# A change to a kernel

A Trainium2 kernel in Tile for eight cores. Each change is traced through the code before it is run; then its result is given, and at the end why.

## The inputs

From the reference program:

~~~python
kernel_name = 'mk_conv_seq_d2_conv_nchw512_ab2378'
~~~

The reference program's inputs, by name, type and shape, before any split over the cores:

~~~text
x: bfloat16 [8, 512, 32, 32]
L0_conv_norm_w: bfloat16 [512]
L0_conv_norm_b: bfloat16 [512]
L0_conv_qkv_w: bfloat16 [1536, 512]
L0_conv_qkv_b: bfloat16 [1536]
L0_conv_proj_w: bfloat16 [512, 512]
L0_conv_proj_b: bfloat16 [512]
L1_conv_gn_w: bfloat16 [512]
L1_conv_gn_b: bfloat16 [512]
L1_conv_proj_w: bfloat16 [1536, 512]
L1_conv_proj_b: bfloat16 [1536]
L1_conv_out_w: bfloat16 [512, 512]
L1_conv_out_b: bfloat16 [512]
~~~

## The kernel

This version passes the check below.

~~~python
import contextlib
from concourse import mybir
from concourse.libnrt import PhysicalAddress, get_dma_mask_from_physical, logical_to_physical_core_id
from concourse.masks import make_identity
BF = mybir.dt.bfloat16
F32 = mybir.dt.float32
ALU = mybir.AluOpType
ACT = mybir.ActivationFunctionType
ET = mybir.EngineType
EPS = 1e-5
SCALE = 0.125
def input_shard_spec():
    return {"x": (("core_a", "core_b", "hbm"), None, None, None)}
def kernel(tc, ins, outs):
    nc = tc.nc
    PE, DVE, POOL, SCA, SP = nc.tensor, nc.vector, nc.gpsimd, nc.scalar, nc.sync
    x_in = ins["x"].rearrange("b (k p) h w -> p (b k) (h w)", p=128)
    out_v = outs[0].rearrange("r (k p) h w -> p r k (h w)", p=128)
    with contextlib.ExitStack() as stack:
        const = stack.enter_context(tc.sbuf_pool(name="const", bufs=1))
        wts = stack.enter_context(tc.sbuf_pool(name="wts", bufs=1))
        act = stack.enter_context(tc.sbuf_pool(name="act", bufs=1))
        pp = stack.enter_context(tc.sbuf_pool(name="pp", bufs=8))
        sm = stack.enter_context(tc.sbuf_pool(name="sm", bufs=3))
        psS = stack.enter_context(tc.psum_pool(name="psS", bufs=2))
        psO = stack.enter_context(tc.psum_pool(name="psO", bufs=1))
        psM = stack.enter_context(tc.psum_pool(name="psM", bufs=2))
        manual = stack.enter_context(contextlib.ExitStack())
        manual.enter_context(tc.manual_schedule(engines={ET.PE}))
        def m_tile():
            return psM.tile([128, 512], F32, name="ps_m", tag="m")
        obank = [psO.tile([128, 2, 256], F32, name=f"obank{i}") for i in range(2)]
        def s_tile():
            return psS.tile([128, 2, 512], F32, name="ps_s", tag="s")
        ident = const.tile([128, 128], BF, name="ident")
        make_identity(nc, ident[:])
        warm = const.tile([128, 1], F32, name="warm")
        DVE.memset(warm[:], 0.0)
        SCA.activation(warm[:], warm[:], ACT.Exp)
        xs = [act.tile([128, 1024], BF, name=f"xs{k}") for k in range(4)]
        for k in range(4):
            SP.dma_start(out=xs[k][:], in_=x_in[:, k, :])
        wn = {}
        def load_w(L, eng):
            wq = ins["L0_conv_qkv_w"] if L == 0 else ins["L1_conv_proj_w"]
            wp = ins["L0_conv_proj_w"] if L == 0 else ins["L1_conv_out_w"]
            t = wts.tile([128, 4, 4, 512], BF, name=f"wn{L}", tag="big")
            wn[L] = t
            for s in (1, 0, 2, 3):
                if s == 3:
                    eng.dma_start(out=t[:, s], in_=wp.rearrange("(t p) c -> p t c", p=128))
                elif L == 0:
                    eng.dma_start(out=t[:, s], in_=wq[s * 512:(s + 1) * 512].rearrange("(t p) c -> p t c", p=128))
                else:
                    v = wq.rearrange("(t two s d) c -> two s d t c", two=2, s=3, d=64)
                    for two in range(2):
                        eng.dma_start(out=t[two * 64:(two + 1) * 64, s], in_=v[two, s])
        vec = const.tile([48, 128], BF, name="vec")
        def rows(name):
            return ins[name].rearrange("(t p) -> t p", p=128)
        SCA.dma_start(out=vec[0:4], in_=rows("L0_conv_norm_w"))
        SCA.dma_start(out=vec[4:8], in_=rows("L0_conv_norm_b"))
        SCA.dma_start(out=vec[8:20], in_=rows("L0_conv_qkv_b"))
        SCA.dma_start(out=vec[20:24], in_=rows("L0_conv_proj_b"))
        load_w(0, SP)
        POOL.dma_start(out=vec[24:28], in_=rows("L1_conv_gn_w"))
        POOL.dma_start(out=vec[28:32], in_=rows("L1_conv_gn_b"))
        pb = ins["L1_conv_proj_b"].rearrange("(t two s d) -> s t two d", two=2, s=3, d=64)
        for s in range(3):
            POOL.dma_start(out=vec[32 + 4 * s:36 + 4 * s].rearrange("t (two d) -> t two d", two=2), in_=pb[s])
        POOL.dma_start(out=vec[44:48], in_=rows("L1_conv_out_b"))
        def group_matrix(name, val):
            g = const.tile([128, 128], F32, name=name)
            POOL.memset(g[:], val)
            gv = g[:].rearrange("p (g e) -> p g e", e=16)
            POOL.affine_select(out=gv, in_=gv, compare_op=ALU.is_ge, fill=0.0, base=0,
                               pattern=[[-16, 8], [0, 16]], channel_multiplier=1)
            POOL.affine_select(out=gv, in_=gv, compare_op=ALU.is_ge, fill=0.0, base=15,
                               pattern=[[16, 8], [0, 16]], channel_multiplier=-1)
            return g
        G = group_matrix("G", 1.0 / 16.0)
        G34 = group_matrix("G34", 0.75 / 16.0)
        GS = group_matrix("GS", 1.0 / 16384.0)
        ones = const.tile([128, 1], BF, name="ones")
        POOL.memset(ones[:], 1.0)
        mhalf = const.tile([128, 4], F32, name="mhalf")
        POOL.memset(mhalf[:], -0.5)
        WT = {}
        for L in range(2):
            for s in range(4):
                WT[L, s] = wts.tile([128, 4, 512], BF, name=f"WT{L}_{s}")
        def w_transpose(L, s, half, evac, big):
            if big:
                pv = s_tile()[:].rearrange("p a b -> p (a b)").bitcast(BF)[:, 0:1024]
            else:
                pv = m_tile()[:].bitcast(BF)
            pv = pv.rearrange("p (k t o) -> p k t o", k=4, t=2)
            for t in range(2):
                for k in range(4):
                    PE.transpose(pv[:, k, t, :], wn[L][:, s, 2 * half + t, k * 128:(k + 1) * 128], ident[:])
            dst = WT[L, s][:, :, half * 256:(half + 1) * 256]
            src = pv.rearrange("p k t o -> p k (t o)")
            if evac == "act":
                SCA.copy(out=dst, in_=src)
            else:
                DVE.tensor_copy(out=dst, in_=src)
        vecT = const.tile([128, 48], F32, name="vecT")
        vecB = const.tile([128, 48], BF, name="vecB")
        biasT, biasB, bprime = {}, {}, {}
        for L in range(2):
            biasT[L] = const.tile([128, 12], F32, name=f"biasT{L}")
            biasB[L] = const.tile([128, 4], BF, name=f"biasB{L}")
            bprime[L] = const.tile([128, 4], F32, name=f"bprime{L}")
        def bias_block(L, ss):
            vo = 24 * L
            ps = m_tile()
            for s in ss:
                for o in range(4):
                    for k in range(4):
                        PE.matmul(ps[:, s * 4 + o:s * 4 + o + 1], WT[L, s][:, k, o * 128:(o + 1) * 128],
                                  vecB[:, vo + 4 + k:vo + 5 + k], start=(k == 0), stop=(k == 3))
                sl = slice(s * 4, s * 4 + 4)
                DVE.tensor_tensor(out=biasT[L][:, sl], in0=ps[:, sl], in1=vecT[:, vo + 8 + s * 4:vo + 12 + s * 4], op=ALU.add)
                if s == 2:
                    DVE.tensor_copy(out=biasB[L][:], in_=biasT[L][:, 8:12])
        def bprime_block(L):
            ps = m_tile()
            for o in range(4):
                for k in range(4):
                    PE.matmul(ps[:, o:o + 1], WT[L, 3][:, k, o * 128:(o + 1) * 128], biasB[L][:, k:k + 1],
                              start=(k == 0), stop=(k == 3))
            DVE.tensor_tensor(out=bprime[L][:], in0=ps[:, 0:4], in1=vecT[:, 24 * L + 20:24 * L + 24], op=ALU.add)
        def gn_scale(L, ps):
            gs = sm.tile([128, 4, 2], F32, name=f"gs{L}", tag="gs", bufs=1)
            DVE.tensor_copy(out=gs[:], in_=ps)
            va = sm.tile([128, 4], F32, name=f"va{L}", tag="va", bufs=1)
            DVE.tensor_tensor(out=va[:], in0=gs[:, :, 0], in1=gs[:, :, 0], op=ALU.mult)
            DVE.scalar_tensor_tensor(out=va[:], in0=gs[:, :, 1], scalar=EPS, in1=va[:], op0=ALU.add, op1=ALU.subtract)
            rs = sm.tile([128, 4], F32, name=f"rs{L}", tag="rs", bufs=1)
            POOL.tensor_tensor(out=rs[:], in0=va[:], in1=mhalf[:], op=ALU.pow)
            a = sm.tile([128, 4], F32, name=f"ga{L}", tag="ga", bufs=1)
            DVE.tensor_tensor(out=a[:], in0=rs[:], in1=vecT[:, 24 * L:24 * L + 4], op=ALU.mult)
            return gs, a
        def gn_apply(L, src, gs, a):
            hs = [act.tile([128, 1024], BF, name=f"h{L}_{k}", tag=f"h{k}") for k in range(4)]
            for half in range(2):
                sl = slice(half * 512, half * 512 + 512)
                for k in range(4):
                    DVE.tensor_scalar(out=hs[k][:, sl], in0=src[k][:, sl], scalar1=gs[:, k, 0:1], scalar2=a[:, k:k + 1],
                                      op0=ALU.subtract, op1=ALU.mult)
            return hs
        y1 = [act.tile([128, 1024], BF, name=f"y1_{k}") for k in range(4)]
        sqj = act.tile([128, 1024], BF, name="sqj")
        mv = sm.tile([128, 4, 2], F32, name="mv", tag="mv", bufs=1)
        m2 = sm.tile([128, 4], F32, name="m2", tag="m2", bufs=1)
        for k in (0, 2, 3):
            st = sm.tile([128, 2, 6], F32, name=f"st{k}", tag=f"st{k}", bufs=1)
            for half in range(2):
                DVE.bn_stats(out=st[:, half, :], in_=xs[k][:, half * 512:(half + 1) * 512])
            DVE.bn_aggr(out=mv[:, k, :], in_=st[:].rearrange("p a b -> p (a b)"))
        SCA.activation(sqj[:], xs[1][:], ACT.Copy, scale=1.0 / 1024.0, accum_out=mv[:, 1, 0:1])
        SCA.activation(sqj[:], xs[1][:], ACT.Square, scale=1.0 / 32.0, accum_out=mv[:, 1, 1:2])
        DVE.tensor_tensor(out=m2[:], in0=mv[:, :, 0], in1=mv[:, :, 0], op=ALU.mult)
        DVE.memset(m2[:, 1:2], 0.0)
        ps = m_tile()
        pvec = ps[:].bitcast(BF)[:, 0:48]
        PE.transpose(pvec, vec[:], ident[0:48, 0:48])
        DVE.tensor_copy(out=vecT[:], in_=pvec)
        DVE.tensor_copy(out=vecB[:], in_=pvec)
        w_transpose(0, 1, 0, "act", True)
        psg = m_tile()
        psgv = psg[:, 0:8].rearrange("p (k c) -> p k c", c=2)
        PE.matmul(psgv, G[:], mv[:], start=True, stop=False, skip_group_check=True)
        PE.matmul(psgv[:, :, 1], G[:], m2[:], start=False, stop=True, skip_group_check=True)
        gs0, a0 = gn_scale(0, psgv)
        w_transpose(0, 0, 0, "act", True)
        w_transpose(0, 1, 1, "act", True)
        w_transpose(0, 0, 1, "act", True)
        bias_block(0, (1, 0))
        st1 = [sm.tile([128, 3, 6], F32, name=f"st1_{k}", tag=f"st1_{k}", bufs=1) for k in range(4)]
        lastsum = sm.tile([128, 4, 2], F32, name="lastsum", tag="lastsum", bufs=1)
        ps1 = {}
        def gn1_partial():
            mv1 = sm.tile([128, 4, 2], F32, name="mv1", tag="mv1", bufs=1)
            for k in range(4):
                DVE.bn_aggr(out=mv1[:, k, :], in_=st1[k][:].rearrange("p a b -> p (a b)"))
            m21 = sm.tile([128, 4], F32, name="m21", tag="m21", bufs=1)
            DVE.tensor_tensor(out=m21[:], in0=mv1[:, :, 0], in1=mv1[:, :, 0], op=ALU.mult)
            DVE.tensor_tensor(out=mv1[:, :, 1], in0=m21[:], in1=mv1[:, :, 1], op=ALU.add)
            t = s_tile()
            ps1[0] = t[:, 0, 0:8].rearrange("p (k c) -> p k c", c=2)
            PE.matmul(ps1[0], G34[:], mv1[:], start=True, stop=False)
        def layer(L, h, order, plan, emit_out):
            vo = 24 * L
            qT = [act.tile([128, 1024], BF, name=f"qT{L}_{p}", tag=f"qT{p}") for p in range(4)]
            kT = [act.tile([128, 1024], BF, name=f"kT{L}_{p}", tag=f"kT{p}") for p in range(4)]
            V = {}
            for jp in range(4):
                for hh in range(2):
                    V[jp, hh] = act.tile([128, 2, 4, 64], BF, name=f"V{L}_{jp}_{hh}", tag=f"V{jp}_{hh}")
            def qk(s, p, half, eng="dve"):
                ps = m_tile()
                for k in range(4):
                    PE.matmul(ps[:], WT[L, s][:, k, p * 128:(p + 1) * 128], h[k][:, half * 512:(half + 1) * 512],
                              start=(k == 0), stop=(k == 3))
                dst = (qT if s == 0 else kT)[p][:, half * 512:(half + 1) * 512]
                bias = biasT[L][:, s * 4 + p:s * 4 + p + 1]
                if eng == "act":
                    SCA.activation(dst, ps[:], ACT.Identity, bias=bias)
                else:
                    DVE.tensor_scalar(out=dst, in0=ps[:], scalar1=bias, scalar2=None, op0=ALU.add)
            def vb(jp, hh):
                ps = m_tile()[:].rearrange("p (j c) -> p j c", j=2)
                for j2 in range(2):
                    jt = jp * 2 + j2
                    for k in range(4):
                        PE.matmul(ps[:, j2, :], h[k][:, jt * 128:(jt + 1) * 128], WT[L, 2][:, k, hh * 256:(hh + 1) * 256],
                                  start=(k == 0), stop=(k == 3))
                DVE.tensor_copy(out=V[jp, hh][:], in_=ps.rearrange("p j (h d) -> p j h d", d=64))
            OT = {}
            for iq in range(4):
                OT[iq] = act.tile([128, 4, 256], BF, name=f"OT{L}_{iq}", tag=f"OT{iq}")
            den = act.tile([128, 16, 4], F32, name=f"den{L}", tag=f"den{L}")
            def s_step(p, iq, jp):
                ps = s_tile()
                for j2 in range(2):
                    jt = jp * 2 + j2
                    for c in range(2):
                        for hd in range(2):
                            r = slice(hd * 64, hd * 64 + 64)
                            PE.matmul(ps[c * 64:c * 64 + 64, hd, j2 * 256:(j2 + 1) * 256],
                                      kT[p][r, jt * 128 + c * 64:jt * 128 + c * 64 + 64],
                                      qT[p][r, iq * 256:(iq + 1) * 256], start=True, stop=True)
                P = pp.tile([128, 2, 2, 256], BF, name="P", tag="P")
                SCA.activation(P[:].rearrange("p a b c -> p (a b c)"), ps[:].rearrange("p a b -> p (a b)"),
                               ACT.Exp, scale=SCALE)
                return P
            otiles, asum, tsum, rexp = {}, {}, {}, {}
            def fl(t):
                return t[:].rearrange("p a b c -> p (a b c)")
            def presum(u, jp, P, Pprev):
                last = (u == 15)
                if jp == 1:
                    a = sm.tile([128, 2, 2, 256], BF, name="a01", tag="a01", bufs=2)
                    (DVE if last else POOL).tensor_tensor(out=fl(a), in0=fl(Pprev), in1=fl(P), op=ALU.add)
                    asum[u] = a
                elif jp == 3:
                    b = sm.tile([128, 2, 2, 256], BF, name="a23", tag="a23", bufs=1)
                    DVE.tensor_tensor(out=fl(b), in0=fl(Pprev), in1=fl(P), op=ALU.add)
                    DVE.tensor_tensor(out=fl(asum[u]), in0=fl(asum[u]), in1=fl(b), op=ALU.add)
            def av_step(u, p, iq, jp, P):
                if jp == 0:
                    otiles[u] = (obank[0][:, u % 2, :], obank[1][:, u % 2, :])
                o = otiles[u]
                for j2 in range(2):
                    for half in range(2):
                        for hd in range(2):
                            hg = 2 * p + hd
                            r = slice(half * 64, half * 64 + 64)
                            PE.matmul(o[half][hd * 64:hd * 64 + 64], V[jp, hg // 4][r, j2, hg % 4, :],
                                      P[r, hd, j2, :], start=(jp == 0 and j2 == 0), stop=(jp == 3 and j2 == 1),
                                      skip_group_check=True)
                if jp == 3:
                    t = sm.tile([128, 256], F32, name="t", tag="t")
                    DVE.tensor_copy(out=t[:], in_=o[0])
                    DVE.tensor_tensor(out=t[:], in0=o[1], in1=t[:], op=ALU.add)
                    tsum[u] = t
            def den_block(u):
                ps = m_tile()
                a = asum.pop(u)
                for hd in range(2):
                    for it in range(2):
                        for j2 in range(2):
                            PE.matmul(ps[:, hd * 2 + it:hd * 2 + it + 1], a[:, hd, j2, it * 128:(it + 1) * 128], ones[:],
                                      start=(j2 == 0), stop=(j2 == 1))
                DVE.tensor_copy(out=den[:, u, :], in_=ps[:, 0:4])
                ri = sm.tile([128, 4], F32, name="ri", tag="ri")
                DVE.reciprocal(out=ri[:], in_=den[:, u, :])
                rb = sm.tile([128, 2, 2, 64], BF, name="rb", tag="rb")
                (DVE if u == 15 else POOL).tensor_copy(
                    out=rb[:], in_=ri[:].rearrange("p (h t) -> p t h", h=2).unsqueeze(3).broadcast_to([128, 2, 2, 64]))
                rexp[u] = rb
            def norm_block(u, p, iq):
                pv = m_tile()[:].bitcast(BF)[:, 0:256].rearrange("p (t c) -> p t c", t=2)
                rb = rexp.pop(u)
                for it in range(2):
                    PE.transpose(pv[:, it, :], rb[:, it].rearrange("p h d -> p (h d)"), ident[:])
                DVE.tensor_tensor(out=OT[iq][:, p, :], in0=pv.rearrange("p t c -> p (t c)"), in1=tsum.pop(u)[:], op=ALU.mult)
            def proj(iq, o2):
                ps = m_tile()[:].rearrange("p (o t) -> p o t", o=2)
                for oo in range(2):
                    o = o2 * 2 + oo
                    for k in range(4):
                        PE.matmul(ps[:, oo, :], WT[L, 3][:, k, o * 128:(o + 1) * 128], OT[iq][:, k, :],
                                  start=(k == 0), stop=(k == 3))
                for oo in range(2):
                    o = o2 * 2 + oo
                    emit_out(iq, o, ps[:, oo, :], bprime[L][:, o:o + 1])
            pend = {}
            def proj_begin(iq):
                ps = s_tile()[:].rearrange("p a (b t) -> p (a b) t", b=2)
                pend[iq] = ps
                for o in range(4):
                    for k in range(3):
                        PE.matmul(ps[:, o, :], WT[L, 3][:, k, o * 128:(o + 1) * 128], OT[iq][:, k, :],
                                  start=(k == 0 and o % 2 == 0), stop=False, skip_group_check=True)
            def proj_end(iq):
                ps = pend.pop(iq)
                for o in range(4):
                    PE.matmul(ps[:, o, :], WT[L, 3][:, 3, o * 128:(o + 1) * 128], OT[iq][:, 3, :], start=False,
                              stop=(o % 2 == 1), skip_group_check=True)
                for o in range(4):
                    emit_out(iq, o, ps[:, o, :], bprime[L][:, o:o + 1])
            env = dict(qk=qk, vb=vb, proj=proj, bprime=lambda: bprime_block(L), bias=lambda ss: bias_block(L, ss),
                       proj_begin=proj_begin, proj_end=proj_end)
            fill, tail = plan(env)
            qk(1, 0, 0)
            qk(0, 0, 0, "act")
            qk(1, 0, 1)
            qk(0, 0, 1, "act")
            steps = [(u, p, iq, jp) for u, (p, iq) in enumerate(order) for jp in range(4)]
            for u, (p, iq) in enumerate(order):
                if u < 15:
                    fill.setdefault(4 * u + 8, []).append(lambda u=u: den_block(u))
                    fill.setdefault(4 * u + 10, []).insert(0, lambda u=u, p=p, iq=iq: norm_block(u, p, iq))
            Ps = {}
            N = len(steps)
            for n in range(N + 4):
                if n < N:
                    u, p, iq, jp = steps[n]
                    Ps[n] = s_step(p, iq, jp)
                    presum(u, jp, Ps[n], Ps.get(n - 1))
                for f in fill.get(n, []):
                    f()
                if 0 <= n - 2 < N:
                    u, p, iq, jp = steps[n - 2]
                    av_step(u, p, iq, jp, Ps[n - 2])
            den_block(15)
            for f in tail[0]:
                f()
            norm_block(15, *order[15])
            for f in tail[1]:
                f()
        def mk(env, L):
            fill = {}
            def at(n, f, *a):
                fill.setdefault(n, []).append(lambda: f(*a))
            qk, vb = env["qk"], env["vb"]
            at(0, w_transpose, L, 2, 0, "act", False)
            at(0, vb, 0, 0)
            at(1, vb, 1, 0)
            at(2, w_transpose, L, 2, 1, "dve", False)
            at(2, vb, 2, 0)
            at(3, vb, 3, 0)
            at(4, env["bias"], (2,))
            for i, a in enumerate([(1, 1, 0), (0, 1, 0), (1, 1, 1), (0, 1, 1)]):
                at((6, 8, 10, 12)[i], qk, *a)
            for half in range(2):
                at(14 + 2 * half, w_transpose, L, 3, half, "dve", False)
            at(18, env["bprime"])
            seq = [(vb, 0, 1), (qk, 1, 2, 0), (qk, 0, 2, 0), (vb, 1, 1), (qk, 1, 2, 1), (vb, 2, 1), (vb, 3, 1), (qk, 0, 2, 1)]
            for i, (f, *a) in enumerate(seq):
                at((16, 18, 20, 22, 24, 26, 28, 30)[i], f, *a)
            for i, a in enumerate([(1, 3, 0), (0, 3, 0), (1, 3, 1), (0, 3, 1)]):
                at((32, 34, 36, 38)[i], qk, *a)
            for iq, n in ((0, 52), (1, 56)):
                at(n, env["proj"], iq, 0)
                at(n + 2, env["proj"], iq, 1)
            return fill, at
        order = [(0, i) for i in range(4)] + [(1, i) for i in range(4)] + \
                [(2, 0), (2, 1), (3, 0), (3, 1), (2, 2), (3, 2), (2, 3), (3, 3)]
        def out0(iq, o, ps, bias):
            sl = slice(iq * 256, (iq + 1) * 256)
            if iq < 3:
                DVE.scalar_tensor_tensor(out=y1[o][:, sl], in0=ps, scalar=bias, in1=xs[o][:, sl], op0=ALU.add, op1=ALU.add)
                DVE.bn_stats(out=st1[o][:, iq, :], in_=y1[o][:, sl])
            else:
                DVE.scalar_tensor_tensor(out=y1[o][:, sl], in0=ps, scalar=bias, in1=xs[o][:, sl], op0=ALU.add, op1=ALU.add,
                                         accum_out=lastsum[:, o, 0:1])
                SCA.activation(sqj[:, 0:256], y1[o][:, sl], ACT.Square, accum_out=lastsum[:, o, 1:2])
        def plan0(env):
            fill, at = mk(env, 0)
            at(20, lambda: load_w(1, SP))
            for i, (w, half) in enumerate([(1, 0), (1, 1), (0, 0), (0, 1)]):
                at((40, 42, 44, 46)[i], w_transpose, 1, w, half, "dve", False)
            at(64, env["proj"], 2, 0)
            at(64, env["proj"], 2, 1)
            tail = [[lambda: env["proj_begin"](3)], [lambda: env["proj_end"](3)]]
            return fill, tail
        h0 = gn_apply(0, xs, gs0, a0)
        layer(0, h0, order, plan0, out0)
        gn1_partial()
        PE.matmul(ps1[0], GS[:], lastsum[:], start=False, stop=True)
        gs1, a1 = gn_scale(1, ps1[0])
        bias_block(1, (1, 0))
        h1 = gn_apply(1, y1, gs1, a1)
        yo = [act.tile([128, 4, 256], BF, name=f"yo{iq}") for iq in range(4)]
        every = []
        for c in range(4):
            if c < 3:
                every.append(act.tile([128, 8, 1024], BF, name=f"every{c}"))
            else:
                every.append(wts.tile([128, 8, 1024], BF, name=f"every{c}", tag="big"))
        def out1(iq, o, ps, bias):
            DVE.scalar_tensor_tensor(out=yo[iq][:, o, :], in0=ps, scalar=bias, in1=y1[o][:, iq * 256:(iq + 1) * 256],
                                     op0=ALU.add, op1=ALU.add)
        def plan1(env):
            fill, at = mk(env, 1)
            at(64, env["proj"], 2, 0)
            at(64, env["proj"], 2, 1)
            return fill, [[lambda: env["proj_begin"](3)], [lambda: env["proj_end"](3)]]
        layer(1, h1, order, plan1, out1)
        manual.close()
        def flat(t):
            return t[:].rearrange("p k t -> p (k t)")
        with tc.collective(replica_groups=[list(range(8))], shared_outs=[e[:] for e in every], sems=4) as cc:
            for arm in tc.SwitchCoreId([ET.Pool, ET.SP], n=512):
                r = arm.logical % 8
                base = arm.logical - r
                ph = [logical_to_physical_core_id(base + i, arm.node_id_4, trn_type="TRN2") for i in range(8)]
                masks = [get_dma_mask_from_physical(ph[i], ph[0]) for i in range(8)]
                dst = PhysicalAddress.from_phys(ph[0], node_id=arm.node_id_4)
                for c in range(4):
                    if r != 0:
                        cc.remote_dma(every[c][:, r, :], flat(yo[c]), remote_sem=cc.sems[c], pid=dst.pnc,
                                      routing_id=dst.rid, dma_engine_mask=masks[r])
                    else:
                        if c == 0:
                            cc.wait_entry_barrier(synchronizes=[e[:] for e in every])
                        cc.wait_inc(cc.sems[c], sum(bin(masks[i]).count("1") for i in range(1, 8)), acquire=[every[c][:]])
                        sl = slice(c * 256, (c + 1) * 256)
                        SP.dma_start(out=out_v[:, 0, :, sl], in_=yo[c][:])
                        for k in range(4):
                            SP.dma_start(out=out_v[:, 1:8, k, sl], in_=every[c][:, 1:8, k * 256:(k + 1) * 256])
~~~

## The check

Each version is built for the chip and then run in the instruction-level simulator with its race detector on. The run must end, and the outputs must be finite and agree with the reference within bounds. A version can fail by a data race, a semaphore race, a deadlock, NaN or inf, wrong values, a read of memory that it has not written, or a refusal by the build. The simulator fills memory that was never written with NaN and refuses most reads of bytes that still belong to an earlier tile. Tile gives a tile its slot at its first write; tiles of one tag take their slots in the order in which the code first writes them, while other ready work may be reordered; a deadlock over slots is found when the kernel is built. The race detector takes semaphore waits and drains, with what follows from them, as order. Queue order serves between TensorE's matmuls and transposes, except in the row-tile case below; on another engine it does not order a compute instruction's write after an earlier compute instruction's read, whatever the distance. It also counts as data races, when nothing orders them, two engines on one PSUM bank and 32-partition quadrant, reads included; two matmuls from different row tiles of one tiling mode into one bank and quadrant; and two Pool instructions in which different Q7 cores both read or both write the same 16 partitions, the cores being counted from each operand's start partition. A wait on an engine's compute instruction covers its earlier compute instructions. Most reads of SBUF or PSUM bytes last written under another tensor's name are refused, padding included.

## Change 1, to the kernel above

~~~diff
--- before.py
+++ after.py
@@ -29,7 +29,7 @@
         manual.enter_context(tc.manual_schedule(engines={ET.PE}))
         def m_tile():
             return psM.tile([128, 512], F32, name="ps_m", tag="m")
-        obank = [psO.tile([128, 2, 256], F32, name=f"obank{i}") for i in range(2)]
+        obank = [psO.tile([128, 256], F32, name=f"obank{i}") for i in range(2)]
         def s_tile():
             return psS.tile([128, 2, 512], F32, name="ps_s", tag="s")
         ident = const.tile([128, 128], BF, name="ident")
@@ -177,6 +177,8 @@
         w_transpose(0, 1, 1, "act", True)
         w_transpose(0, 0, 1, "act", True)
         bias_block(0, (1, 0))
+        w_transpose(0, 2, 0, "act", True)
+        w_transpose(0, 2, 1, "act", True)
         st1 = [sm.tile([128, 3, 6], F32, name=f"st1_{k}", tag=f"st1_{k}", bufs=1) for k in range(4)]
         lastsum = sm.tile([128, 4, 2], F32, name="lastsum", tag="lastsum", bufs=1)
         ps1 = {}
@@ -250,7 +252,7 @@
                     DVE.tensor_tensor(out=fl(asum[u]), in0=fl(asum[u]), in1=fl(b), op=ALU.add)
             def av_step(u, p, iq, jp, P):
                 if jp == 0:
-                    otiles[u] = (obank[0][:, u % 2, :], obank[1][:, u % 2, :])
+                    otiles[u] = (obank[0][:], obank[1][:])
                 o = otiles[u]
                 for j2 in range(2):
                     for half in range(2):
@@ -322,19 +324,22 @@
             for u, (p, iq) in enumerate(order):
                 if u < 15:
                     fill.setdefault(4 * u + 8, []).append(lambda u=u: den_block(u))
-                    fill.setdefault(4 * u + 10, []).insert(0, lambda u=u, p=p, iq=iq: norm_block(u, p, iq))
+                    fill.setdefault(min(4 * u + 12, 67), []).insert(0, lambda u=u, p=p, iq=iq: norm_block(u, p, iq))
             Ps = {}
             N = len(steps)
             for n in range(N + 4):
                 if n < N:
                     u, p, iq, jp = steps[n]
                     Ps[n] = s_step(p, iq, jp)
-                    presum(u, jp, Ps[n], Ps.get(n - 1))
+                    if jp == 1:
+                        presum(u, jp, Ps[n], Ps[n - 1])
                 for f in fill.get(n, []):
                     f()
                 if 0 <= n - 2 < N:
                     u, p, iq, jp = steps[n - 2]
                     av_step(u, p, iq, jp, Ps[n - 2])
+                    if jp == 3:
+                        presum(u, jp, Ps[n - 2], Ps[n - 3])
             den_block(15)
             for f in tail[0]:
                 f()
@@ -346,26 +351,15 @@
             def at(n, f, *a):
                 fill.setdefault(n, []).append(lambda: f(*a))
             qk, vb = env["qk"], env["vb"]
-            at(0, w_transpose, L, 2, 0, "act", False)
-            at(0, vb, 0, 0)
-            at(1, vb, 1, 0)
-            at(2, w_transpose, L, 2, 1, "dve", False)
-            at(2, vb, 2, 0)
-            at(3, vb, 3, 0)
-            at(4, env["bias"], (2,))
-            for i, a in enumerate([(1, 1, 0), (0, 1, 0), (1, 1, 1), (0, 1, 1)]):
-                at((6, 8, 10, 12)[i], qk, *a)
-            for half in range(2):
-                at(14 + 2 * half, w_transpose, L, 3, half, "dve", False)
-            at(18, env["bprime"])
-            seq = [(vb, 0, 1), (qk, 1, 2, 0), (qk, 0, 2, 0), (vb, 1, 1), (qk, 1, 2, 1), (vb, 2, 1), (vb, 3, 1), (qk, 0, 2, 1)]
-            for i, (f, *a) in enumerate(seq):
-                at((16, 18, 20, 22, 24, 26, 28, 30)[i], f, *a)
-            for i, a in enumerate([(1, 3, 0), (0, 3, 0), (1, 3, 1), (0, 3, 1)]):
-                at((32, 34, 36, 38)[i], qk, *a)
-            for iq, n in ((0, 52), (1, 56)):
-                at(n, env["proj"], iq, 0)
-                at(n + 2, env["proj"], iq, 1)
+            for jp in range(4):
+                at(jp, vb, jp, 0)
+            T = [(6, qk, 1, 1, 0), (6, qk, 0, 1, 0), (8, env["bias"], (2,)), (10, qk, 1, 1, 1), (10, qk, 0, 1, 1),
+                 (12, vb, 0, 1), (14, w_transpose, L, 3, 0, "dve", False), (14, vb, 1, 1), (16, vb, 2, 1),
+                 (18, w_transpose, L, 3, 1, "dve", False), (18, vb, 3, 1), (20, env["bprime"]), (20, qk, 1, 2, 0), (22, qk, 0, 2, 0),
+                 (22, qk, 1, 2, 1), (26, qk, 0, 2, 1), (28, qk, 1, 3, 0), (30, qk, 0, 3, 0), (30, qk, 1, 3, 1), (34, qk, 0, 3, 1),
+                 (54, env["proj"], 0, 0), (56, env["proj"], 0, 1), (58, env["proj"], 1, 0), (60, env["proj"], 1, 1)]
+            for n, f, *a in T:
+                at(n, f, *a)
             return fill, at
         order = [(0, i) for i in range(4)] + [(1, i) for i in range(4)] + \
                 [(2, 0), (2, 1), (3, 0), (3, 1), (2, 2), (3, 2), (2, 3), (3, 3)]
@@ -381,8 +375,8 @@
         def plan0(env):
             fill, at = mk(env, 0)
             at(20, lambda: load_w(1, SP))
-            for i, (w, half) in enumerate([(1, 0), (1, 1), (0, 0), (0, 1)]):
-                at((40, 42, 44, 46)[i], w_transpose, 1, w, half, "dve", False)
+            for i, (w, half) in enumerate([(1, 0), (1, 1), (0, 0), (0, 1), (2, 0), (2, 1)]):
+                at((38, 40, 42, 46, 48, 50)[i], w_transpose, 1, w, half, "dve", False)
             at(64, env["proj"], 2, 0)
             at(64, env["proj"], 2, 1)
             tail = [[lambda: env["proj_begin"](3)], [lambda: env["proj_end"](3)]]
~~~

### Trace

1. Hunks in order.
- `obank` goes from `[128, 2, 256]` to `[128, 256]` F32, two tiles, still one PSUM bank each.
- Two calls `w_transpose(0, 2, half, "act", True)` are added after `bias_block(0, (1, 0))`; they use tag "s" and write WT[0, 2].
- `otiles[u]` becomes both whole banks instead of column half `u % 2`.
- `norm_block` moves from step 4u+10 to min(4u+12, 67); it uses `rb`, `t`, `m` and OT.
- `presum` at jp 1 stays; at jp 3 it moves from step 4u+3 to after `av_step` at 4u+5; it uses P, a01 and a23.
- The `mk` table is rewritten: WT[L, 2] transposes go, and vb, qk, bias, bprime, WT[L, 3] transposes and proj move.
- `plan0` adds `w_transpose(1, 2, 0/1)` and uses steps 38, 40, 42, 46, 48, 50.

2. PSUM space and shapes. psS is 2 slots of 2 banks, psO 2 tiles padded to a bank, psM 2 slots: 4 + 2 + 2 = 8 banks, as before. `o[half][hd*64:hd*64+64]` is [64, 256], and the moving operand `P[r, hd, j2, :]` has 256 columns. `DVE.tensor_copy(out=t[:], in_=o[0])` copies [128, 256] to [128, 256]. Shapes agree.

3. Does reusing the same columns for each u overwrite an unread sum? For u=0, `av_step` runs at n = 2, 3, 4, 5; at n=5 (jp 3) DVE copies o[0] and adds o[1]. For u=1 the first matmul, `start=(jp == 0 and j2 == 0)`, is written at n=6, after those DVE reads in the code. Both banks are Tile-tracked tiles, so the write waits for the reads. For u=15 the first write is at n=62 and u=14's evacuation is at n=61. The cost is a PE stall, not a lost value.

4. Written-bits and row tiles in those banks. The Trainium skill's PSUM page says a starting matmul clears the bits of the bank in the quadrants written. The hd=0 output covers partitions 0-63 and hd=1 covers 64-127, so their quadrants are disjoint. Each starts at j2=0, jp=0 and the other seven matmuls accumulate. Row tile `half` always writes `o[half]`, so row tiles 0 and 64 never share a bank. Nothing else writes obank. The groups stay sound.

5. Can the new WAR wait form a cycle? PE runs in written order. `av_step(u+1)` needs DVE's two evacuations, which need only matmuls of `av_step(u)`, already earlier on PE, and a `t` slot. With `t` at 3 slots, u's tile is written at 4u+5 and last read by the norm at 4u+12; tile u+3 is first written at 4u+17. At the end, t[15] at n=65 needs t[12], released at norm 60. No back edge appears.

6. Early WT[0, 2]. The source is `wn[0][:, 2, ...]`, loaded by `load_w(0, SP)`, third in `(1, 0, 2, 3)`. The destination has halves 0:256 and 256:512, both written. The s tile as BF is sliced `[:, 0:1024]`, which is 2 KiB, one bank; each run of 128 bf16 elements is even and aligned, so the transposes' pair writes land properly. ACT reading bf16 from PSUM into SBUF is legal. `vb(0, 0)` at n=0 follows. Layer 0's first reader is covered.

7. WT[1, 2] for layer 1, whose `mk` no longer transposes it. `plan0` does so at 48 and 50: entries `(2, 0), (2, 1)`, six entries for six steps. The source wn[1] is written at n=20 by `load_w(1, SP)`. Tag "big" has one slot, so wn0's last read must precede it: `w_transpose(0, 3, 1)` is at 18, before 20. No reader of wn[0] is written later, so the slot hand-over does not deadlock. `every3` takes the same slot after layer 1, where wn[1]'s last read is at step 18.

8. V and qk deadlines. `vb(jp, 0)` runs at n=jp in fills, and `av_step` reads V[jp, 0] at n=jp+2. V[., 1] is first read at u=8, n=34; the last `vb(3, 1)` is at 18. For p=1, `s_step` starts at n=16; qT/kT[1] finish at 10. For p=2 it starts at n=32; the pieces come at 20, 22, 22, 26. For p=3, u=10 starts at n=40; the pieces come at 28, 30, 30, 34. All four halves are present in each case. The last h0 reader is step 34, before h1 is written.

9. Bias chain. `bias((2,))` at 8 reads WT[L, 2] and writes biasB. `bprime` at 20 reads WT[L, 3], transposed at 14 and 18, and biasB. First proj is at 54. The tuple `(8, env["bias"], (2,))` unpacks to a = [(2,)], the expected argument; `bprime` gets none. Order holds.

10. `presum` at jp 3. For u=0, n=5: steps[3] gives jp=3, so P is Ps[3] and Pprev Ps[2]; a01 was set at n=1. For u=7, n=33 uses Ps[31] and Ps[30]. For u=15, n=65 uses Ps[63] and Ps[62]; the loop reaches 67. The reassigned u is that of the second unpacking, so the key matches. `den_block(u)` pops at 4u+8, later than 4u+5, and u=15's follows the loop. P has 8 slots: P[4u+2] is last read at step 4u+5, while its slot is next written at 4u+10. a01 with 2 slots: u+2 is written at 4u+9, after den(u) at 4u+8. a23 with one slot is written and consumed inside one step.

11. Is a norm late for its proj? proj 0 needs u=10, norm at 52, proj at 54. proj 1 needs u=11, norm at 56, proj at 58 and 60. proj 2 needs u=13, norm at 64, and proj 2 is also at 64; `insert(0, ...)` puts the norm first in fill[64], so the OT write precedes the read. `proj_begin(3)` needs k = 0..2: u=3, u=7 and u=14, the last at min(68, 67) = 67, inside `range(N + 4)` = 0..67. k=3 is left to `proj_end` after `norm_block(15)`. The min is precisely what closes this.

12. `rb` and `ri` have 3 slots: rb[u] lives from 4u+8 to 4u+12, and rb[u+3] comes at 4u+20. den(14) at 64 precedes its norm at 67. The m tiles are each filled on PE and evacuated before a third is needed, and no m tile stays open across steps. The norm's DVE multiply has one PSUM input and one SBUF input, which is legal.

13. Weighing. Every moved consumer still follows its producer, and slot reuse goes forward only. The riskiest new access is the start matmul into the undivided obank, closed by the evacuation `DVE.tensor_tensor(out=t[:], in0=o[1], in1=t[:], op=ALU.add)` written one step earlier in the same tracked tile. The next riskiest is proj 2 at step 64, closed by `insert(0, ...)`. The forecast is that the check passes.

Verdict before the run: it passes the check (chance of passing: 93 in 100).

### Result

The version passed the check.

## Why change 1 passed

A near version read memory that it had not written, or went out of bounds:

~~~text
concourse.bass_interp.WorkerFailure: Worker process crashed during simulation: 1 (exit code 1), 2 (exit code 1), 3 (exit code 1), 4 (exit code 1), 5 (exit code 1), 6 (exit code 1), 7 (exit code 1), 8 (exit code 1)
Worker 1 raised RuntimeError: Attempt to read data for sbuf tensor OT0_3_356 (id: 77) accessed memory that's uninitialized
(The other workers' errors are in this exception's `raised`, and on stderr.)
~~~

From that version to this one:

~~~diff
--- before.py
+++ after.py
@@ -325,5 +325,5 @@
                 if u < 15:
                     fill.setdefault(4 * u + 8, []).append(lambda u=u: den_block(u))
-                    fill.setdefault(4 * u + 12, []).insert(0, lambda u=u, p=p, iq=iq: norm_block(u, p, iq))
+                    fill.setdefault(min(4 * u + 12, 67), []).insert(0, lambda u=u, p=p, iq=iq: norm_block(u, p, iq))
             Ps = {}
             N = len(steps)
~~~

The tightest spot is the normalisation of u=14, `order[14]` = (2, 3). It alone writes `OT[3][:, 2, :]`, which `proj_begin(3)` reads through `for k in range(3)`, after the loop. Only `for f in fill.get(n, [])` runs the fill entries, inside `for n in range(N + 4)`; N is 64, so n ends at 67. The rule comes from this code: an entry keyed above 67 is silently dropped.

The change moves the block from `4 * u + 10` (66 for u=14, which kept the earlier kernel safe) to `min(4 * u + 12, 67)`. Without the min the key is 68 and the block never runs. The near version differs only in that line, and its message reports uninitialized bytes of `OT0_3`: layer 0, iq 3. The reader is likely the k=2 matmul of `proj_begin(3)`; the message names no instruction.

With the min, the block runs at 67. Its `rb` was made by `den_block(14)` at 64 and its `t` at 61. Block u=13 lands at 64 together with `proj` 2, and `insert(0, ...)` puts it in front. u=15 is normalised outside the loop, and `proj_end` alone reads its slice, k=3.

On a chip. No chip run of this version is shown, and a pass in the simulator leaves that open.

The trace in hindsight. The forecast was right. Step 11 decided it: it recounted u=14 as "min(68, 67) = 67", inside 0..67, and named the min as what closes the case, which the near version's message confirms. Step 13 ranked the undivided `obank` and `proj` 2 instead of that line, though the tracked evacuation at 4u+5 before the next start at 4u+6 does hold. The pass settles the slot questions of steps 5, 10 and 12. No step rested on left-out lines.

To carry over. When work is delayed in a table of steps that a bounded loop drains, compute the key of the last entry against the loop's end, and check that each delayed write still precedes the reads placed after the loop.
